# Semaphore waits on the tensor engine in the attention phase of a fused patch-embed, attention and mixture-of-experts kernel: idle and repeated waits dropped, and the projection semaphore renamed and extended

A Trainium2 kernel in raw Bass, reviewed for correctness before it was run.

## The reference

~~~python
import numpy as np
import jax
import jax.numpy as jnp
def _softmax(x, axis=-1):
    return jax.nn.softmax(x, axis=axis)
def _gelu(x):
    return jax.nn.gelu(x, approximate=True)
def _silu(x):
    return jax.nn.silu(x)
def _sigmoid(x):
    return jax.nn.sigmoid(x)
def _layernorm(x, axis=-1, eps=1e-05):
    m = jnp.mean(x, axis=axis, keepdims=True)
    v = jnp.var(x, axis=axis, keepdims=True)
    return (x - m) / jnp.sqrt(v + eps)
def _scatter_add(tgt, idx, src, axis=0):
    return tgt.at[idx].add(src)
def _segment_sum(src, seg, n):
    return jax.ops.segment_sum(src, seg, n)
kernel_name = 'mk_early_fusion_d1_tok_img768_r4_188ae3'
def setup_inputs(seed: int=0):
    np.random.seed(seed)
    _w = jnp.asarray
    def _rec_inputs():
        import jax
        import jax.numpy as jnp
        _rk = jax.random.key(seed)
        x = -0.000356955 + 1 * jax.random.normal(jax.random.fold_in(_rk, 1), (8, 3, 112, 112), jnp.float32)
        txt = -0.00143004 + 1.14228 * jax.random.normal(jax.random.fold_in(_rk, 2), (8, 128, 192), jnp.float32)
        return (x, txt)
    x, txt = _rec_inputs()
    def _L0_tok_setup():
        import jax, jax.numpy as jnp
        import numpy as np
        PATCH = 16
        POS_GRID = (14, 14)
        EMBED = 192
        C_IN = 3
        def _nearest_resize(x, out_h, out_w):
            _, _, h, w = x.shape
            ih = jnp.arange(out_h) * h // out_h
            iw = jnp.arange(out_w) * w // out_w
            return x[:, :, ih][:, :, :, iw]
        key = jax.random.key(seed)
        k1, k2, k3, k4, k5 = jax.random.split(key, 5)
        im = jax.random.normal(k1, (128, C_IN, 224, 224), dtype=jnp.float32)
        W = jax.random.normal(k2, (C_IN * PATCH * PATCH, EMBED), dtype=jnp.float32) * 0.02
        b = jax.random.normal(k3, (EMBED,), dtype=jnp.float32) * 0.02
        positions = jax.random.normal(k4, (1, EMBED, POS_GRID[0], POS_GRID[1]), dtype=jnp.float32)
        cls_embedding = jax.random.normal(k5, (1, 1, EMBED), dtype=jnp.float32)
        return {'im': im, 'W': W, 'b': b, 'positions': positions, 'cls_embedding': cls_embedding}
    _L0_tok_all = _L0_tok_setup()
    _L0_tok_in = {k: v for k, v in _L0_tok_all.items() if k in ('W', 'b', 'positions', 'cls_embedding')}
    del _L0_tok_all
    def _L0_attn_setup():
        import jax, jax.numpy as jnp
        import numpy as np
        import math
        B, S, E = (2, 512, 192)
        H = 12
        V = 50257
        EPS = 1e-05
        def _layernorm(x, w):
            mu = jnp.mean(x, axis=-1, keepdims=True)
            var = jnp.mean(jnp.square(x - mu), axis=-1, keepdims=True)
            return (x - mu) * jax.lax.rsqrt(var + EPS) * w
        key = jax.random.key(seed)
        ks = jax.random.split(key, 7)
        x = jax.random.normal(ks[0], (B, S, E), dtype=jnp.float32)
        e = jax.random.normal(ks[1], (B, S, E), dtype=jnp.float32)
        p = jax.random.normal(ks[2], (B, S, E), dtype=jnp.float32)
        ln_w = jnp.ones((E,), dtype=jnp.float32)
        W_qk = 0.02 * jax.random.normal(ks[3], (H, E), dtype=jnp.float32)
        W_o = 0.02 / math.sqrt(2 * 12) * jax.random.normal(ks[4], (E, H * E), dtype=jnp.float32)
        wte = 0.02 * jax.random.normal(ks[5], (V, E), dtype=jnp.float32)
        return {'x': x, 'e': e, 'p': p, 'ln_w': ln_w, 'W_qk': W_qk, 'W_o': W_o, 'wte': wte}
    _L0_attn_all = _L0_attn_setup()
    _L0_attn_in = {k: v for k, v in _L0_attn_all.items() if k in ('e', 'p', 'ln_w', 'W_qk', 'W_o', 'wte')}
    del _L0_attn_all
    def _L0_ffn_setup():
        import jax, jax.numpy as jnp
        import numpy as np
        DIM = 192
        HID = 128
        E = 16
        G = 8
        TOPK_G = 4
        TOPK_E = 4
        SCALE = 2.5
        B, S = (2, 512)
        key = jax.random.key(seed)
        ks = jax.random.split(key, 9)
        init = lambda k, shape: jax.random.normal(k, shape, dtype=jnp.float32) * 0.02
        z = lambda shape: jnp.zeros(shape, jnp.float32)
        return {'x': jax.random.normal(ks[0], (B, S, DIM), dtype=jnp.float32), 'gate_w': init(ks[1], (DIM, E)), 'gate_b': z((E,)), 'bias': z((E,)), 'Wu': init(ks[2], (E, DIM, HID)), 'bu': z((E, HID)), 'Wg': init(ks[3], (E, DIM, HID)), 'bg': z((E, HID)), 'Wd': init(ks[4], (E, HID, DIM)), 'bd': z((E, DIM)), 'sWu': init(ks[5], (DIM, HID)), 'sbu': z((HID,)), 'sWg': init(ks[6], (DIM, HID)), 'sbg': z((HID,)), 'sWd': init(ks[7], (HID, DIM)), 'sbd': z((DIM,))}
    _L0_ffn_all = _L0_ffn_setup()
    _L0_ffn_in = {k: v for k, v in _L0_ffn_all.items() if k in ('gate_w', 'gate_b', 'bias', 'Wu', 'bu', 'Wg', 'bg', 'Wd', 'bd', 'sWu', 'sbu', 'sWg', 'sbg', 'sWd', 'sbd')}
    del _L0_ffn_all
    return {'x': x, 'txt': txt, 'L0_tok_W': _L0_tok_in['W'], 'L0_tok_b': _L0_tok_in['b'], 'L0_tok_positions': _L0_tok_in['positions'], 'L0_tok_cls_embedding': _L0_tok_in['cls_embedding'], 'L0_attn_e': _L0_attn_in['e'], 'L0_attn_p': _L0_attn_in['p'], 'L0_attn_ln_w': _L0_attn_in['ln_w'], 'L0_attn_W_qk': _L0_attn_in['W_qk'], 'L0_attn_W_o': _L0_attn_in['W_o'], 'L0_attn_wte': _L0_attn_in['wte'], 'L0_ffn_gate_w': _L0_ffn_in['gate_w'], 'L0_ffn_gate_b': _L0_ffn_in['gate_b'], 'L0_ffn_bias': _L0_ffn_in['bias'], 'L0_ffn_Wu': _L0_ffn_in['Wu'], 'L0_ffn_bu': _L0_ffn_in['bu'], 'L0_ffn_Wg': _L0_ffn_in['Wg'], 'L0_ffn_bg': _L0_ffn_in['bg'], 'L0_ffn_Wd': _L0_ffn_in['Wd'], 'L0_ffn_bd': _L0_ffn_in['bd'], 'L0_ffn_sWu': _L0_ffn_in['sWu'], 'L0_ffn_sbu': _L0_ffn_in['sbu'], 'L0_ffn_sWg': _L0_ffn_in['sWg'], 'L0_ffn_sbg': _L0_ffn_in['sbg'], 'L0_ffn_sWd': _L0_ffn_in['sWd'], 'L0_ffn_sbd': _L0_ffn_in['sbd']}
def reference(x, txt, L0_tok_W, L0_tok_b, L0_tok_positions, L0_tok_cls_embedding, L0_attn_e, L0_attn_p, L0_attn_ln_w, L0_attn_W_qk, L0_attn_W_o, L0_attn_wte, L0_ffn_gate_w, L0_ffn_gate_b, L0_ffn_bias, L0_ffn_Wu, L0_ffn_bu, L0_ffn_Wg, L0_ffn_bg, L0_ffn_Wd, L0_ffn_bd, L0_ffn_sWu, L0_ffn_sbu, L0_ffn_sWg, L0_ffn_sbg, L0_ffn_sWd, L0_ffn_sbd):
    import jax
    import jax.numpy as jnp
    def _L0_tok_ref(im, W, b, positions, cls_embedding):
        import jax, jax.numpy as jnp
        import numpy as np
        PATCH = 16
        POS_GRID = (14, 14)
        EMBED = 192
        C_IN = 3
        def _nearest_resize(x, out_h, out_w):
            _, _, h, w = x.shape
            ih = jnp.arange(out_h) * h // out_h
            iw = jnp.arange(out_w) * w // out_w
            return x[:, :, ih][:, :, :, iw]
        B, C, H, Wd = im.shape
        ph, pw = (PATCH, PATCH)
        gh, gw = (H // ph, Wd // pw)
        patches = im.reshape(B, C, gh, ph, gw, pw)
        patches = patches.transpose(0, 2, 4, 1, 3, 5).reshape(B, gh * gw, C * ph * pw)
        pos = _nearest_resize(positions, gh, gw)
        pos = pos.reshape(1, EMBED, gh * gw).transpose(0, 2, 1)
        embeds = jnp.einsum('bsp,pd->bsd', patches, W) + b + pos
        cls_tok = jnp.broadcast_to(cls_embedding, (B, 1, EMBED))
        return jnp.concatenate((cls_tok, embeds), axis=1)
    def _L0_attn_ref(x, e, p, ln_w, W_qk, W_o, wte):
        import jax, jax.numpy as jnp
        import numpy as np
        import math
        B, S, E = (2, 512, 192)
        H = 12
        V = 50257
        EPS = 1e-05
        def _layernorm(x, w):
            mu = jnp.mean(x, axis=-1, keepdims=True)
            var = jnp.mean(jnp.square(x - mu), axis=-1, keepdims=True)
            return (x - mu) * jax.lax.rsqrt(var + EPS) * w
        xb, sb, eb = x.shape
        xn = _layernorm(x, ln_w)
        avg_wte = jnp.mean(wte, axis=0)
        Q = xn[:, None, :, :] * W_qk[None, :, None, :]
        attn = jnp.einsum('bhse,bhte->bhst', Q, Q) / math.sqrt(eb)
        causal = jnp.tril(jnp.ones((sb, sb), dtype=bool))
        attn = jnp.where(causal[None, None], attn, -jnp.inf)
        attn = jax.nn.softmax(attn, axis=-1)
        Vv = xn[:, None, :, :] - avg_wte[None, None, None, :]
        out = jnp.einsum('bhst,bhte->bhse', attn, Vv)
        N_reg = 1.0 / jnp.arange(1, sb + 1, dtype=jnp.float32)
        out = out * N_reg[None, None, :, None]
        out = out.transpose(0, 2, 1, 3).reshape(xb, sb, H * eb)
        out = out @ W_o.T
        return out
    def _L0_ffn_ref(x, gate_w, gate_b, bias, Wu, bu, Wg, bg, Wd, bd, sWu, sbu, sWg, sbg, sWd, sbd):
        import jax, jax.numpy as jnp
        import numpy as np
        DIM = 192
        HID = 128
        E = 16
        G = 8
        TOPK_G = 4
        TOPK_E = 4
        SCALE = 2.5
        B, S = (2, 512)
        orig_shape = x.shape
        xt = x.reshape(-1, DIM)
        T = xt.shape[0]
        scores = jax.nn.softmax(xt @ gate_w + gate_b, axis=-1)
        orig_scores = jax.lax.stop_gradient(scores)
        s = scores + bias[None, :]
        s3 = s.reshape(T, G, E // G)
        group_scores = jax.lax.top_k(s3, 2)[0].sum(-1)
        gidx = jax.lax.top_k(group_scores, TOPK_G)[1]
        gmask = jnp.any(jnp.arange(G)[None, None, :] == gidx[:, :, None], axis=1)
        s_masked = jnp.where(gmask[:, :, None], s3, -jnp.inf).reshape(T, E)
        _, idx = jax.lax.top_k(s_masked, TOPK_E)
        w = jnp.take_along_axis(orig_scores, idx, axis=1) * SCALE
        w_full = jnp.zeros((T, E), xt.dtype).at[jnp.arange(T)[:, None], idx].add(w)
        up = jax.nn.silu(jnp.einsum('td,edh->teh', xt, Wu) + bu)
        gt = jnp.einsum('td,edh->teh', xt, Wg) + bg
        act = up * gt * w_full[:, :, None]
        y = jnp.einsum('teh,ehd->td', act, Wd) + w_full @ bd
        sh = jax.nn.silu(xt @ sWu + sbu) * (xt @ sWg + sbg)
        y = y + sh @ sWd + sbd
        return y.reshape(orig_shape)
    h = _L0_tok_ref(x, L0_tok_W, L0_tok_b, L0_tok_positions, L0_tok_cls_embedding)
    h = jnp.concatenate([h, txt], axis=1)
    h = h + _L0_attn_ref(_layernorm(h, axis=-1), L0_attn_e, L0_attn_p, L0_attn_ln_w, L0_attn_W_qk, L0_attn_W_o, L0_attn_wte)
    h = h + _L0_ffn_ref(_layernorm(h, axis=-1), L0_ffn_gate_w, L0_ffn_gate_b, L0_ffn_bias, L0_ffn_Wu, L0_ffn_bu, L0_ffn_Wg, L0_ffn_bg, L0_ffn_Wd, L0_ffn_bd, L0_ffn_sWu, L0_ffn_sbu, L0_ffn_sWg, L0_ffn_sbg, L0_ffn_sWd, L0_ffn_sbd)
    return h
_drawn_inputs = setup_inputs
def setup_inputs(seed=0):
    import zlib
    import numpy as np
    out = dict(_drawn_inputs(seed))
    spreads = {'L0_attn_ln_w': (1.0, 0.6),
     'L0_ffn_gate_b': (0.0, 0.669),
     'L0_ffn_bias': (0.0, 0.1),
     'L0_ffn_bu': (0.0, 0.8),
     'L0_ffn_bg': (0.0, 0.8),
     'L0_ffn_bd': (0.0, 0.663),
     'L0_ffn_sbu': (0.0, 0.8),
     'L0_ffn_sbg': (0.0, 0.8),
     'L0_ffn_sbd': (0.0, 0.6)}
    factors = {'L0_tok_b': 6.029,
     'L0_attn_W_qk': 41.009,
     'L0_attn_W_o': 3.262,
     'L0_attn_wte': 64.0,
     'L0_ffn_gate_w': 3.406,
     'L0_ffn_Wu': 8.0,
     'L0_ffn_Wg': 8.0,
     'L0_ffn_Wd': 8.0,
     'L0_ffn_sWu': 6.964,
     'L0_ffn_sWg': 6.916,
     'L0_ffn_sWd': 6.476}
    for name, (base, spread) in spreads.items():
        noise = np.random.default_rng([zlib.crc32(name.encode()), seed]).standard_normal(out[name].shape)
        drawn = base * np.exp(spread * noise) if base else spread * noise
        out[name] = jnp.asarray(drawn.astype(out[name].dtype))
    for name, factor in factors.items():
        out[name] = (out[name] * factor).astype(out[name].dtype)
    return out
~~~

## The kernel before

This version passed the check below.

Parts that the change does not touch are left out, as marked.

~~~python
from contextlib import ExitStack
import concourse.bass as bass
from concourse import mybir
F32 = mybir.dt.float32
BF16 = mybir.dt.bfloat16
ALU = mybir.AluOpType
ACT = mybir.ActivationFunctionType
AX = mybir.AxisListType
P = 128
EPS = 1e-5
MASKED = -1e30
NEVER = -3e38
class Tally:
    def __init__(self, sem):
        self.sem, self.base, self.n = sem, 0, 0
    @property
    def at(self):
        return self.base + self.n
    def mark(self, ins):
        ins.then_inc(self.sem, 1)
        self.n += 1
    def restart(self, base):
        self.base, self.n = base, 0
def early_fusion_kernel(nc, x, txt, tok_W, tok_b, tok_pos, tok_cls, ln_w, W_qk, W_o, wte,
                        gate_w, gate_b, bias, Wu, bu, Wg, bg, Wd, bd, sWu, sbu, sWg, sbg, sWd, sbd, out):
    B, C, HI, WI = x.shape
    NTXT, E = txt.shape[1:]
    PS = 16
    G = HI // PS
    NIMG = 1 + G * G
    S = NIMG + NTXT
    TAIL = S - P
    NH = W_qk.shape[0]
    EB = E - P
    V = wte.shape[0]
    NE = Wu.shape[0]
    HID = Wu.shape[2]
    PAIRS = B // 2
    GRP = 4
    UPB = NH // GRP
    UPP = 2 * UPB
    SP = P + 64
    CW = 2 * S
    TT = 2 * TAIL
    COLS = [(0, P), (CW - P, P), (P, TT)]
    NCH = NH * E // P
    SCALE = float(E) ** -0.5
    KC = C * PS * PS // P
    BG = B * G
    WROWS = V // P
    WR = 49
    WREST = V - P * WROWS
    assert TAIL <= 64 and EB == 64 and HID == P and WROWS == WR * B and NH == GRP * UPB
    NT = 3 * PAIRS
    TG = NE // 2
    TOPK = 4
    ROUTE = 2.5
    NW = NE + 1
    with ExitStack() as ctx:
        def sb(name, shape, dt=F32):
            return ctx.enter_context(nc.sbuf_tensor(name, shape, dt))
        def sem(name):
            return ctx.enter_context(nc.semaphore(name))
        bank = [ctx.enter_context(nc.psum_tensor(f"bank{n}", [P, 512], F32)) for n in range(8)]
# ... lines 65 to 83 left out
        def part_of(area, at, *shape):
# ... lines 85 to 89 left out
            return area[0:shape[0], at:at + n].rearrange(f"p ({' '.join(names)}) -> p {' '.join(names)}", **dims)
        wo_raw = part_of(area_a, 0, P, 2, NCH, P)
        xpat = part_of(area_b, 0, BG, C, G, PS * PS)
        woT = sb("woT", [P, NCH, E])
        wqk = sb("wqk", [NH, E])
        w2a = sb("w2a", [P, NH])
# ... lines 96 to 106 left out
        R = sb("R", [P, NT, E])
# ... lines 108 to 125 left out
        pT1 = sb("pT1", [64, GRP, TAIL])
        oT = sb("oT", [P, NCH, CW])
        ximg = oT[0:BG].rearrange("p c t -> p (c t)")[:, 0:C * PS * WI].rearrange("p (c w) -> p c w", c=C)
        wacc = sb("wacc", [P, WR, E])
# ... lines 130 to 170 left out
        s_wops = sem("s_wops")
        s_woT = sem("s_woT")
        s_wqps = sem("s_wqps")
        s_w2 = sem("s_w2")
        var_ready = sem("var_ready")
        rstd_ready = sem("rstd_ready")
        xn_ready = sem("xn_ready")
        xnT_psum = sem("xnT_psum")
        xnT_ready = sem("xnT_ready")
        qa_ready = sem("qa_ready")
        qb_ready = sem("qb_ready")
        scores_main = sem("scores_main")
        scores_tail = sem("scores_tail")
        max_main = sem("max_main")
        max_tail = sem("max_tail")
        exp_main = sem("exp_main")
        exp_tail = sem("exp_tail")
        prob_main = sem("prob_main")
        prob_tail = sem("prob_tail")
        turned_main = sem("turned_main")
        turned_tail = sem("turned_tail")
        probT_main = sem("probT_main")
        probT_tail = sem("probT_tail")
        pv_done = sem("pv_done")
        ot_act = sem("ot_act")
        ot_dve = sem("ot_dve")
        wo_done = sem("wo_done")
        res_done = sem("res_done")
        wte_in = sem("wte_in")
        wte_rest = sem("wte_rest")
        wsum_ready = sem("wsum_ready")
        avg_psum = sem("avg_psum")
        avg_ready = sem("avg_ready")
        c_psum = sem("c_psum")
        xf_ready = sem("xf_ready")
        xfT_psum = sem("xfT_psum")
        xfT_act = sem("xfT_act")
        xfT_dve = sem("xfT_dve")
        gate_psum = sem("gate_psum")
        gate_ready = sem("gate_ready")
        nmx_ready = sem("nmx_ready")
        gexp = sem("gexp")
        wts_ready = sem("wts_ready")
        wT_psum = sem("wT_psum")
        wT_ready = sem("wT_ready")
        bias_psum = sem("bias_psum")
        bias_added = sem("bias_added")
        w_in = [sem("w_in0"), sem("w_in1")]
        up_ready = sem("up_ready")
        gt_ready = sem("gt_ready")
        silu_ready = sem("silu_ready")
# ... lines 222 to 227 left out
        WLOADS = 7
# ... lines 229 to 231 left out
        def _(sp):
# ... lines 233 to 238 left out
            TM = P - NIMG
# ... lines 240 to 277 left out
        def _(pool):
# ... lines 279 to 311 left out
            pool.wait_ge(pool_own, own.at)
            own.mark(pool.tensor_tensor(nregf[:, 1:2], nregf[:, 1:2], firsthalf[:], ALU.add))
            pool.wait_ge(pool_own, own.at)
            pool.memset(wts[:], 1.0).then_inc(s_const, 1)
# ... lines 316 to 321 left out
            def batch(i, b):
                bt = 2 * i + b
                rstd(2, 2 * bt + 1)
                rstd(2, 2 * bt + 2)
                pool.wait_ge(xnT_ready, 2 * bt + 2)
                pool.tensor_tensor(qb[:, b, 0, :], xb[:, b, :], w2b[:, 0:1].broadcast_to([64, SP]), ALU.mult)
                for h in range(1, NH):
                    last = pool.tensor_scalar(qb[:, b, h, :], xb[:, b, :], w2b[:, h:h + 1], None, ALU.mult)
                last.then_inc(qb_ready, 1)
            def add_rows(c):
                pool.wait_ge(wte_in, 16 * c)
                pool.dma_start(wacc[:], wte_v[bass.ds(c, 1)].rearrange("a p r e -> (a p) r e"),
                               accum_op=ALU.add, max_dma_last_dim=4 * WR * E // 6).then_inc(wte_in, 16)
            pool.wait_ge(s_w2, 2)
            batch(0, 0)
# ... lines 337 to 345 left out
        def _(act):
# ... lines 347 to 365 left out
            for g in range(G):
# ... lines 367 to 369 left out
                act.activation(patT[:, g % 2], bank[g % 2][:, 0:KC * BG].rearrange("p (k t) -> p k t", k=KC),
                               ACT.Copy).then_inc(s_patT, 1)
            def turn_out(b, bt):
                act.wait_ge(xnT_psum, bt + 1)
                act.activation(xa[:, b, :], bank[7][:, 0:SP], ACT.Copy).then_inc(xnT_ready, 1)
                act.activation(xb[:, b, :], bank[7][0:64, SP:2 * SP], ACT.Copy).then_inc(xnT_ready, 1)
            def exps(u, U):
                sl = u % 2
                act.wait_ge(max_main, U + 1)
                for j in range(GRP):
                    last = act.activation(pm[:, sl, j, :], bank[0][:, j * P:(j + 1) * P], ACT.Exp,
                                          bias=nmax[:, sl, j:j + 1], accum_out=psums[:, sl, j:j + 1])
                last.then_inc(exp_main, 1)
                act.wait_ge(max_tail, U + 1)
                for k in range(2):
                    last = act.activation(pt[:, sl, k, :], bank[1][:, k * S:(k + 1) * S], ACT.Exp,
                                          bias=nmax[:, sl, 4 + k:5 + k], accum_out=psums[:, sl, 4 + k:5 + k])
                last.then_inc(exp_tail, 1)
            def prob_out(u, U):
                act.wait_ge(turned_main, U + 1)
                at = 0 if u < UPB else TAIL
                act.activation(pT0[:, :, at:at + P], bank[2][:, :].rearrange("p (j t) -> p j t", j=GRP),
                               ACT.Copy).then_inc(probT_main, 1)
            def mix_out(u, U):
                g, b = u % UPB, u // UPB
                act.wait_ge(pv_done, 3 * U + 1)
                act.activation(oT[:, 6 * g:6 * g + 2, b * S:(b + 1) * S],
                               bank[4][:, 0:2 * S].rearrange("p (j t) -> p j t", j=2), ACT.Copy).then_inc(ot_act, 1)
            turn_out(0, 0)
            exps(0, 0)
            turn_out(1, 1)
            def pair(i, last):
                U = UPP * i
                for u in range(UPP - 1):
                    exps(u + 1, U + u + 1)
                    if u >= 1:
                        mix_out(u - 1, U + u - 1)
                    if u == 4 and not last:
                        turn_out(0, 2 * i + 2)
                    prob_out(u, U + u)
                mix_out(4, U + 4)
                prob_out(5, U + 5)
                if not last:
                    exps(0, U + 6)
                mix_out(5, U + 5)
                if not last:
                    turn_out(1, 2 * i + 3)
            with act.Fori(0, PAIRS - 1) as i:
# ... lines 418 to 443 left out
        def _(pe):
# ... lines 445 to 462 left out
                          skip_group_check=True)
                pe.matmul(o[0:BG, P:E], posx[0:64, 1, g].rearrange("p b h -> p (b h)"), ident[0:64, 0:64], start=False,
                          stop=True, skip_group_check=True).then_inc(s_embps, 1)
            patch_turn(0)
            pe.wait_ge(s_tokw, 32)
            pe.wait_ge(s_posx, 2)
            for g in range(G):
                if g + 1 < G:
                    patch_turn(g + 1)
                patch_embed(g)
            pe.wait_ge(s_small, 32)
            pe.transpose(bank[6][:, 0:NH], wqk[:, 0:P], ident[0:NH, 0:NH])
            pe.transpose(bank[6][0:64, NH:2 * NH], wqk[:, P:E], ident[0:NH, 0:NH]).then_inc(s_wqps, 1)
            pe.wait_ge(s_wo, 16 * 8)
            for c in range(NCH):
                if c >= 2:
                    pe.wait_ge(s_woT, c - 1)
                for part, rows in ((0, P), (1, 64)):
                    last = pe.transpose(bank[4 + c % 2][:, part * P:part * P + rows], wo_raw[0:rows, part, c, :],
                                        ident[0:rows, 0:rows])
                last.then_inc(s_wops, 1)
            def turn_in(b, bt):
                pe.wait_ge(xn_ready, bt + 1)
                pe.wait_ge(xnT_ready, 2 * bt)
                pe.transpose(bank[7][:, 0:P], xn[:, b, 0, 0:P], ident[:])
                pe.transpose(bank[7][:, P:SP], xn[0:64, b, 1, 0:P], ident[0:64, 0:64])
                pe.transpose(bank[7][0:64, SP:SP + P], xn[:, b, 0, P:E], ident[:])
                pe.transpose(bank[7][0:64, SP + P:2 * SP], xn[0:64, b, 1, P:E], ident[0:64, 0:64]).then_inc(xnT_psum, 1)
            def scores(u, U):
                g, b = u % UPB, u // UPB
                h = GRP * g
                if g == 0:
                    bt = U // UPB if isinstance(U, int) else None
                main = bank[0][:, :].rearrange("p (j t) -> p j t", j=GRP)
                pe.wait_ge(exp_main, U)
                pe.matmul(main, xa[:, b, 0:P], qa[:, b, h:h + GRP, 0:P], start=True, stop=False)
                pe.matmul(main, xb[:, b, 0:P], qb[:, b, h:h + GRP, 0:P], start=False, stop=False)
                pe.matmul(main, identb[:], cmask[:].rearrange("p (a t) -> p a t", a=1).broadcast_to([P, GRP, P]),
                          start=False, stop=True).then_inc(scores_main, 1)
                pe.wait_ge(exp_tail, U)
                for half in range(2):
                    o = bank[1][64 * half:64 * half + 64, 0:2 * S].rearrange("p (j t) -> p j t", j=2)
                    hh = h + 2 * half
                    pe.matmul(o, xa[:, b, P:SP], qa[:, b, hh:hh + 2, 0:S], start=True, stop=False)
                    pe.matmul(o, xb[:, b, P:SP], qb[:, b, hh:hh + 2, 0:S], start=False, stop=True)
                o = bank[1][:, 0:2 * S].rearrange("p (j t) -> p j t", j=2)[:, :, P:S]
                pe.matmul(o, identb[:], tmask[:, 0:TAIL].rearrange("p (a t) -> p a t", a=1).broadcast_to([P, 2, TAIL]),
                          start=False, stop=True, skip_group_check=True).then_inc(scores_tail, 1)
            def queries_in(bt):
                pe.wait_ge(qa_ready, bt + 1)
                pe.wait_ge(qb_ready, bt + 1)
            def turn_probs(u, U):
                sl = u % 2
                pe.wait_ge(prob_main, U + 1)
                pe.wait_ge(probT_main, U)
                for j in range(GRP):
                    last = pe.transpose(bank[2][:, j * P:(j + 1) * P], pm[:, sl, j, :], ident[:])
                last.then_inc(turned_main, 1)
                pe.wait_ge(prob_tail, U + 1)
                pe.wait_ge(probT_tail, 2 * U)
                for k in range(2):
                    pe.transpose(bank[3][:, k * P:(k + 1) * P], pt[:, sl, k, 0:P], ident[:])
                    last = pe.transpose(bank[3][0:TAIL, (2 + k) * P:(3 + k) * P], pt[:, sl, k, P:S], ident[:])
                last.then_inc(turned_tail, 1)
            def mix(u, U, i):
                b = u // UPB
                tl = slice(P, S) if b == 0 else slice(0, TAIL)
                pe.wait_ge(probT_main, U + 1)
                pe.wait_ge(probT_tail, 2 * U + 2)
                if u == 0:
                    pe.wait_ge(res_done, 3 * i)
                for q in range(2):
                    if q == 0:
                        pe.wait_ge(ot_act, U)
                    else:
                        pe.wait_ge(ot_dve, 2 * U)
                    o = bank[4 + q][:, 0:2 * S].rearrange("p (j t) -> p j t", j=2)
                    pe.matmul(o, xn[:, b, 0, 0:P], pT0[:, 2 * q:2 * q + 2, :], start=True, stop=True)
                    pe.matmul(o[:, :, tl], xn[0:TAIL, b, 1, 0:P], pT1[0:TAIL, 2 * q:2 * q + 2, :], start=False,
                              stop=True, skip_group_check=True).then_inc(pv_done, 1)
                for jj in range(2):
                    o = bank[6][64 * jj:64 * jj + 64, 0:2 * S].rearrange("p (q t) -> p q t", q=2)
                    pe.matmul(o, xn[:, b, 0, P:E], pT0[:, jj:GRP:2, :], start=True, stop=True)
                    last = pe.matmul(o[:, :, tl], xn[0:TAIL, b, 1, P:E], pT1[0:TAIL, jj:GRP:2, :], start=False,
                                     stop=True, skip_group_check=True)
                last.then_inc(pv_done, 1)
            def project(U):
                pe.wait_ge(ot_act, U + UPP)
                pe.wait_ge(ot_dve, 2 * (U + UPP))
                for t, (at, n) in enumerate(COLS):
                    o = bank[4][:, t * E:(t + 1) * E] if t < 2 else bank[5][0:TT, 0:E]
                    for c in range(NCH):
                        last = pe.matmul(o, oT[:, c, at:at + n], woT[:, c, :], start=(c == 0), stop=(c == NCH - 1))
                    if t >= 1:
                        last.then_inc(wo_done, 1)
            turn_in(0, 0)
            queries_in(0)
            scores(0, 0)
            turn_in(1, 1)
            def pair(i, last):
                U = UPP * i
                for u in range(UPP - 1):
                    if u + 1 == UPB:
                        queries_in(2 * i + 1)
                    scores(u + 1, U + u + 1)
                    if u >= 1:
                        mix(u - 1, U + u - 1, i)
                    if u == 4 and not last:
                        turn_in(0, 2 * i + 2)
                    turn_probs(u, U + u)
                mix(4, U + 4, i)
                turn_probs(5, U + 5)
                if not last:
                    queries_in(2 * i + 2)
                    scores(0, U + 6)
                mix(5, U + 5, i)
                project(U)
                if not last:
                    turn_in(1, 2 * i + 3)
            pe.wait_ge(s_woT, NCH)
            with pe.Fori(0, PAIRS - 1) as i:
                pair(i, False)
            pair(PAIRS - 1, True)
            pe.wait_ge(wsum_ready, 1)
            pe.matmul(bank[7][:, 0:1], wsum[:, 0:P], vmean[:], start=True, stop=True)
            pe.matmul(bank[7][0:64, 1:2], wsum[:, P:E], vmean[:], start=True, stop=True)
            pe.matmul(bank[7][64:P, 1:2], wsum[:, P:E], vmean[:], start=True, stop=True).then_inc(avg_psum, 1)
            pe.wait_ge(avg_ready, 1)
            for c in range(NCH):
                m = 0 if c % 3 < 2 else 1
                last = pe.matmul(bank[6][:, 0:E], avg[:, m:m + 1].broadcast_to([P, P]), woT[:, c, :],
                                 start=(c == 0), stop=(c == NCH - 1))
            last.then_inc(c_psum, 1)
            def turn_ffn(i):
                pe.wait_ge(xf_ready, i + 1)
                if i >= 2:
                    pe.wait_ge(xfT_act, i - 1)
                    pe.wait_ge(xfT_dve, i - 1)
                for t, (at, n) in enumerate(COLS):
                    pe.transpose(bank[i % 2][:, at:at + n], xf[0:n, i % 2, t, 0:P], ident[0:n, 0:n])
                    last = pe.transpose(bank[2 + i % 2][0:64, at:at + n], xf[0:n, i % 2, t, P:E], ident[0:n, 0:n])
                last.then_inc(xfT_psum, 1)
            def gate(i):
# ... lines 606 to 632 left out
            def down(n, st_, k):
                sl = n % 2
                pe.wait_ge(hid_ready, st_ + 1)
                for t, (at, rows) in enumerate(COLS):
                    if n >= 2 and t != 1:
                        pe.wait_ge(acc_done, 2 * (st_ - 1) - (1 if t == 0 else 0))
                    o = bank[4 + sl][:, t * E:(t + 1) * E] if t < 2 else bank[6 + sl][0:TT, 0:E]
                    last = pe.matmul(o, hidT[:, sl, at:at + rows], wdn[:, k, :], start=True, stop=True)
                    if t >= 1:
                        last.then_inc(down_done, 1)
            def expert_steps(n0, st0, j, first, last):
                count = PAIRS if first else 2 * PAIRS
                for m in range(count):
                    n, s_ = n0 + m, st0 + m
                    if not (last and m == count - 1):
                        if (n + 1) % PAIRS == 0:
                            k = ((n + 1) // PAIRS) % 2
                            if first:
                                pe.wait_ge(w_in[1], 16 * WLOADS)
                            elif k == 0:
                                pe.wait_ge(w_in[0], 16 * WLOADS * j + 32 * WLOADS)
                            else:
                                pe.wait_ge(w_in[1], 16 * WLOADS * j + 32 * WLOADS)
                        up_gate(n + 1, s_ + 1, ((n + 1) // PAIRS) % 2)
# ... lines 657 to 659 left out
            up_gate(0, 0, 0)
            expert_steps(0, 0, None, True, False)
            pe.wait_ge(wts_ready, 1)
            pe.wait_ge(acc_done, 2 * PAIRS)
# ... lines 664 to 677 left out
        def _(dve):
# ... lines 679 to 689 left out
            dve.wait_ge(s_pos, 32)
            for part, rows in ((0, P), (1, 64)):
                grid = posr[0:rows, part, :].rearrange("p (h a w c) -> p h a w c", h=G, a=2, c=2)
                for g in range(G):
                    src = grid[:, :, 0, g, 0].rearrange("p (a h) -> p a h", a=1).broadcast_to([rows, B, G])
                    last = dve.tensor_copy(posx[0:rows, part, g], src)
                last.then_inc(s_posx, 1)
            dve.wait_ge(s_const, 1)
            own.mark(dve.reciprocal(nreg[:], nregf[:]))
            dve.wait_ge(dve_own, own.at)
            own.mark(dve.tensor_scalar(nnreg[:], nreg[:], -1.0, None, ALU.mult))
            for g in range(G):
                dve.wait_ge(s_embps, g + 1)
                dve.tensor_copy(emb[:, g, :], bank[2 + g % 2][0:BG, 0:E]).then_inc(s_embsb, 1)
            dve.wait_ge(s_wqps, 1)
            link(dve.tensor_copy(w2a[:], bank[6][:, 0:NH]))
            link(dve.tensor_copy(w2b[:], bank[6][0:64, NH:2 * NH]))
            dve.scalar_tensor_tensor(out=w2a[:], in0=w2a[:], scalar=SCALE, in1=w2a[:], op0=ALU.mult,
                                     op1=ALU.mult).then_inc(s_w2, 1)
            dve.scalar_tensor_tensor(out=w2b[:], in0=w2b[:], scalar=SCALE, in1=w2b[:], op0=ALU.mult,
                                     op1=ALU.mult).then_inc(s_w2, 1)
            for c in range(NCH):
                dve.wait_ge(s_wops, c + 1)
                dve.tensor_copy(woT[:, c, :], bank[4 + c % 2][:, 0:E]).then_inc(s_woT, 1)
            dve.wait_ge(s_w2, 2)
            dve.wait_ge(s_text, 16 * 4 * B)
            dve.wait_ge(s_emb, 16 * B)
            dve.wait_ge(s_small, 32)
            def stats(tiles, count):
                n = len(tiles)
                for t, src in enumerate(tiles):
                    own.mark(dve.bn_stats(st[0:src.shape[0], t, :], src))
                dve.wait_ge(dve_own, own.at)
                dve.memset(pause[:], 0.0)
                for t, src in enumerate(tiles):
                    own.mark(dve.bn_aggr(mv[0:src.shape[0], t, :], st[0:src.shape[0], t, :]))
                dve.wait_ge(dve_own, own.at)
                dve.tensor_scalar(ve[:, 0:n], mv[:, 0:n, 1], EPS, None, ALU.add).then_inc(var_ready, 1)
                dve.wait_ge(rstd_ready, count)
            def normalise(b, bt, h):
                stats([h[:, 0, :], h[:, 1, :]], 2 * bt + 1)
                for t in range(2):
                    own.mark(dve.tensor_scalar(z1[:, t, :], h[:, t, :], mv[:, t, 0:1], rs[:, t:t + 1],
                                               ALU.subtract, ALU.mult))
                dve.wait_ge(dve_own, own.at)
                stats([z1[:, 0, :], z1[:, 1, :]], 2 * bt + 2)
                for t in range(2):
                    own.mark(dve.tensor_scalar(z2[:, t, :], z1[:, t, :], mv[:, t, 0:1], rs[:, t:t + 1],
                                               ALU.subtract, ALU.mult))
                dve.wait_ge(dve_own, own.at)
                dve.tensor_tensor(xn[:, b], z2[:], lnw[:].rearrange("p (a e) -> p a e", a=1).broadcast_to([P, 2, E]),
                                  ALU.mult).then_inc(xn_ready, 1)
            def queries(b, bt):
                dve.wait_ge(xnT_ready, 2 * bt + 2)
                for h in range(NH):
                    last = dve.tensor_scalar(qa[:, b, h, :], xa[:, b, :], w2a[:, h:h + 1], None, ALU.mult)
                last.then_inc(qa_ready, 1)
            def maxima(u, U):
# ... lines 748 to 754 left out
            def divide(u, U):
                sl = u % 2
                dve.wait_ge(exp_main, U + 1)
                dve.wait_ge(exp_tail, U + 1)
                link(dve.reciprocal(rsum[:], psums[:, sl, :]))
                dve.tensor_tensor(pm[:, sl], pm[:, sl],
                                  rsum[:, 0:GRP].rearrange("p (j a) -> p j a", a=1).broadcast_to([P, GRP, P]),
                                  ALU.mult).then_inc(prob_main, 1)
                dve.tensor_tensor(pt[:, sl], pt[:, sl],
                                  rsum[:, GRP:GRP + 2].rearrange("p (j a) -> p j a", a=1).broadcast_to([P, 2, S]),
                                  ALU.mult).then_inc(prob_tail, 1)
            def tails_out(u, U):
                at = P if u < UPB else 0
                dve.wait_ge(turned_tail, U + 1)
                for half in range(2):
                    src = bank[3][:, 0:2 * P].rearrange("p (k a t) -> p k a t", k=2, a=2)[:, :, half, 0:TAIL]
                    last = dve.tensor_copy(pT0[:, 2 * half:2 * half + 2, at:at + TAIL], src)
                last.then_inc(probT_tail, 1)
                for half in range(2):
                    src = bank[3][0:TAIL, 2 * P:4 * P].rearrange("p (k a t) -> p k a t", k=2, a=2)[:, :, half, 0:TAIL]
                    last = dve.tensor_copy(pT1[0:TAIL, 2 * half:2 * half + 2, :], src)
                last.then_inc(probT_tail, 1)
            def mix_out(u, U):
                g, b = u % UPB, u // UPB
                dve.wait_ge(pv_done, 3 * U + 2)
                dve.tensor_copy(oT[:, 6 * g + 3:6 * g + 5, b * S:(b + 1) * S],
                                bank[5][:, 0:2 * S].rearrange("p (j t) -> p j t", j=2)).then_inc(ot_dve, 1)
                dve.wait_ge(pv_done, 3 * U + 3)
                dve.tensor_copy(oT[:, 6 * g + 2:6 * g + 6:3, b * S:(b + 1) * S],
                                bank[6][:, 0:2 * S].rearrange("p (q t) -> p q t", q=2)).then_inc(ot_dve, 1)
            def residual(i):
                for t in range(3):
                    dve.wait_ge(wo_done, 2 * i + (1 if t < 2 else 2))
                    n, m = COLS[t][1], t // 2
                    src = bank[4][:, t * E:(t + 1) * E] if t < 2 else bank[5][0:n, 0:E]
                    old = hin[:, 2 * i + t, 0, :] if t < 2 else htail[0:n, i, :]
                    dve.scalar_tensor_tensor(out=R[0:n, 3 * i + t, :], in0=src, scalar=nreg[0:n, m:m + 1], in1=old,
                                             op0=ALU.mult, op1=ALU.add).then_inc(res_done, 1)
            normalise(0, 0, hin[:, 0])
            queries(0, 0)
            normalise(1, 1, hin[:, 1])
            maxima(0, 0)
            queries(1, 1)
            def pair(i, last):
                U = UPP * i
                for u in range(UPP - 1):
                    divide(u, U + u)
                    maxima(u + 1, U + u + 1)
                    if u >= 1:
                        mix_out(u - 1, U + u - 1)
                    tails_out(u, U + u)
                    if u == 3 and not last:
                        normalise(0, 2 * i + 2, hin[:, 2 * i + 2])
                    if u == 4 and not last:
                        queries(0, 2 * i + 2)
                divide(5, U + 5)
                mix_out(4, U + 4)
                tails_out(5, U + 5)
                if not last:
                    maxima(0, U + 6)
                mix_out(5, U + 5)
                if not last:
                    normalise(1, 2 * i + 3, hin[:, 2 * i + 3])
                else:
                    dve.wait_ge(wte_in, 16 * B)
                    dve.wait_ge(wte_rest, 16)
                    link(dve.tensor_reduce(wsum[:], wacc[:].rearrange("p r e -> p e r"), AX.X, ALU.add))
                    dve.tensor_tensor(wsum[:], wsum[:], wrest[:], ALU.add).then_inc(wsum_ready, 1)
                residual(i)
                if not last:
                    queries(1, 2 * i + 3)
            start = own.at
            per = UPP + 2 * 12
            with dve.Fori(0, PAIRS - 1) as i:
                own.restart(per * i + start)
                pair(i, False)
                assert own.n == per
            own.restart(start + per * (PAIRS - 1))
            pair(PAIRS - 1, True)
            def logits(i):
                dve.wait_ge(gate_psum, i + 1)
                dve.tensor_tensor(lg[:, 3 * i:3 * i + 2, :], bank[4][:, 0:2 * NE].rearrange("p (t e) -> p t e", t=2),
                                  gbb[:].rearrange("p (a e) -> p a e", a=1).broadcast_to([P, 2, NE]), ALU.add)
                dve.tensor_tensor(lg[0:TT, 3 * i + 2, :], bank[4][0:TT, 2 * NE:3 * NE], gbb[0:TT, :],
                                  ALU.add).then_inc(gate_ready, 1)
            dve.wait_ge(avg_psum, 1)
            dve.tensor_copy(avg[:], bank[7][:, 0:2]).then_inc(avg_ready, 1)
            dve.wait_ge(c_psum, 1)
            link(dve.tensor_copy(cbc[:], bank[6][:, 0:E]))
            dve.wait_ge(res_done, 3 * PAIRS)
            for i in range(PAIRS):
                tiles = [R[0:COLS[t][1], 3 * i + t, :] for t in range(3)]
                for t in range(3):
                    n, m = COLS[t][1], t // 2
                    own.mark(dve.scalar_tensor_tensor(out=tiles[t], in0=cbc[0:n, :], scalar=nnreg[0:n, m:m + 1],
                                                      in1=tiles[t], op0=ALU.mult, op1=ALU.add))
                dve.wait_ge(dve_own, own.at)
                stats(tiles, 2 * B + i + 1)
                if i >= 2:
                    dve.wait_ge(xfT_psum, i - 1)
                for t in range(3):
                    n = COLS[t][1]
                    last = dve.tensor_scalar(xf[0:n, i % 2, t, :], tiles[t], mv[0:n, t, 0:1], rs[0:n, t:t + 1],
                                             ALU.subtract, ALU.mult)
                last.then_inc(xf_ready, 1)
                dve.wait_ge(xfT_psum, i + 1)
                dve.tensor_copy(fb[:, i, :], bank[2 + i % 2][0:64, 0:CW]).then_inc(xfT_dve, 1)
                if i >= 1:
                    logits(i - 1)
            logits(PAIRS - 1)
            def rows(v, n):
                return v.rearrange("p (t a) -> p t a", a=1).broadcast_to([P, NT, n])
            dve.wait_ge(gate_ready, PAIRS)
            link(dve.tensor_reduce(mx[:], lg[:], AX.X, ALU.max))
            dve.tensor_tensor(lg[:], lg[:], rows(mx[:], NE), ALU.subtract).then_inc(nmx_ready, 1)
            dve.wait_ge(gexp, 1)
            link(dve.tensor_reduce(mx[:], sc[:], AX.X, ALU.add))
            link(dve.reciprocal(mx[:], mx[:]))
            link(dve.tensor_tensor(sc[:], sc[:], rows(mx[:], NE), ALU.mult))
            link(dve.tensor_tensor(sel[:], sc[:], rbias[:].rearrange("p (a e) -> p a e", a=1).broadcast_to([P, NT, NE]),
                                   ALU.add))
            link(dve.tensor_reduce(gs[:], sel[:].rearrange("p t (g a) -> p t g a", a=2), AX.X, ALU.add))
            def ranks(v, n, t):
                mine = v[:, t, :].rearrange("p (g a) -> p g a", a=1).broadcast_to([P, n, n])
# ... lines 879 to 881 left out
                link(dve.tensor_tensor(c, other, mine, ALU.is_equal))
                link(dve.tensor_tensor(c, c, before[:, 0:n, 0:n], ALU.mult))
                link(dve.tensor_tensor(a, a, c, ALU.add))
                link(dve.tensor_reduce(rank[:, t, 0:n], a, AX.X, ALU.add))
            for t in range(NT):
                ranks(gs, TG, t)
            link(dve.tensor_scalar(gs[:], rank[:, :, 0:TG], float(TOPK), None, ALU.is_lt))
            pairs = gs[:].rearrange("p t (g a) -> p t g a", a=1).broadcast_to([P, NT, TG, 2])
            link(dve.tensor_tensor(sel[:].rearrange("p t (g a) -> p t g a", a=2),
                                   sel[:].rearrange("p t (g a) -> p t g a", a=2), pairs, ALU.mult))
            link(dve.tensor_scalar(gs[:], gs[:], -1.0, -NEVER, ALU.add, ALU.mult))
            link(dve.tensor_tensor(sel[:].rearrange("p t (g a) -> p t g a", a=2),
                                   sel[:].rearrange("p t (g a) -> p t g a", a=2), pairs, ALU.add))
            for t in range(NT):
                ranks(sel, NE, t)
            link(dve.tensor_scalar(rank[:], rank[:], float(TOPK), ROUTE, ALU.is_lt, ALU.mult))
            dve.tensor_tensor(wts[:, :, 0:NE], rank[:], sc[:], ALU.mult).then_inc(wts_ready, 1)
            dve.wait_ge(wts_ready, 1)
            def fuse(n, st_):
# ... lines 901 to 905 left out
                dve.scalar_tensor_tensor(out=hidT[:, sl, 0:CW], in0=bank[2 + sl][:, 0:CW],
                                         scalar=bcol[:, (n // PAIRS) % 2, 1:2], in1=sil[:, sl, :], op0=ALU.add,
                                         op1=ALU.mult).then_inc(hid_ready, 1)
            def gather(n, st_, e):
                sl, i = n % 2, n % PAIRS
                for t in range(3):
                    rows_ = COLS[t][1]
                    if t != 1:
                        dve.wait_ge(down_done, 2 * st_ + (1 if t < 2 else 2))
                    src = bank[4 + sl][:, t * E:(t + 1) * E] if t < 2 else bank[6 + sl][0:TT, 0:E]
                    if t == 0:
                        dve.wait_ge(acc_done, 2 * (st_ - PAIRS + 1)) if n >= PAIRS else None
                    old = R[0:rows_, 3 * i + t, :]
                    last = dve.scalar_tensor_tensor(out=old, in0=src,
                                                    scalar=wts[0:rows_, 3 * i + t, bass.ds(e, 1)], in1=old,
                                                    op0=ALU.mult, op1=ALU.add)
                    if t >= 1:
                        last.then_inc(acc_done, 1)
# ... lines 924 to 934 left out
            for t in range(NT):
                dve.wait_ge(bias_psum, t + 1)
                dve.tensor_tensor(R[0:COLS[t % 3][1], t, :], bank[6 + t % 2][0:COLS[t % 3][1], 0:E],
                                  R[0:COLS[t % 3][1], t, :], ALU.add).then_inc(bias_added, 1)
            dve.wait_ge(bias_added, NT)
            def two_experts(j, last):
                for m in range(2 * PAIRS):
                    n, s_ = PAIRS + m, 2 * PAIRS * j + PAIRS + m
                    if m == PAIRS - 1:
                        dve.wait_ge(w_in[0], 16 * WLOADS * j + 32 * WLOADS)
                    if m == 2 * PAIRS - 1 and not last:
                        dve.wait_ge(w_in[1], 16 * WLOADS * j + 32 * WLOADS)
                    if not (last and m == 2 * PAIRS - 1):
                        fuse(n + 1, s_ + 1)
                    gather(n, s_, 2 * j + m // PAIRS)
# ... lines 950 to 952 left out
_INS = ['x', 'txt', 'L0_tok_W', 'L0_tok_b', 'L0_tok_positions', 'L0_tok_cls_embedding', 'L0_attn_ln_w', 'L0_attn_W_qk',
# ... lines 954 to 956 left out
_OUTS = [((8, 178, 192), 'float32')]
def kernel(**inputs):
# ... lines 959 to 964 left out
    for name in _INS:
        a = _np.ascontiguousarray(inputs[name])
        arrays[f"in_{name}_dram"] = a
        args.append(nc.dram_tensor(f"in_{name}_dram", a.shape, _mybir.dt.from_np(a.dtype), kind="ExternalInput").ap())
    for i, (shape, dtype) in enumerate(_OUTS):
        dt = _mybir.dt.from_np(_np.dtype(dtype))
        args.append(nc.dram_tensor(f"out_{i}_dram", shape, dt, kind="ExternalOutput").ap())
# ... lines 972 to 975 left out
~~~

## The change

The tensor engine's stream held waits for zero and waits that an earlier wait on the same engine already covers; the change takes them out. Score and transpose helpers skip their wait on the first unit. `turn_probs` relies on the waits in the preceding `mix`, and the first `mix` of a pair relies on the preceding `project`. `res_done` becomes `proj_read`, whose first increment comes from the last `woT` copy, so one wait of `3 * i + 1` guards the output banks in every pair, the first included.

~~~diff
--- before.py
+++ after.py
@@ -194,9 +194,9 @@
         pv_done = sem("pv_done")
         ot_act = sem("ot_act")
         ot_dve = sem("ot_dve")
         wo_done = sem("wo_done")
-        res_done = sem("res_done")
+        proj_read = sem("proj_read")
         wte_in = sem("wte_in")
         wte_rest = sem("wte_rest")
         wsum_ready = sem("wsum_ready")
         avg_psum = sem("avg_psum")
@@ -482,25 +482,26 @@
                                         ident[0:rows, 0:rows])
                 last.then_inc(s_wops, 1)
             def turn_in(b, bt):
                 pe.wait_ge(xn_ready, bt + 1)
-                pe.wait_ge(xnT_ready, 2 * bt)
+                if not isinstance(bt, int) or bt:
+                    pe.wait_ge(xnT_ready, 2 * bt)
                 pe.transpose(bank[7][:, 0:P], xn[:, b, 0, 0:P], ident[:])
                 pe.transpose(bank[7][:, P:SP], xn[0:64, b, 1, 0:P], ident[0:64, 0:64])
                 pe.transpose(bank[7][0:64, SP:SP + P], xn[:, b, 0, P:E], ident[:])
                 pe.transpose(bank[7][0:64, SP + P:2 * SP], xn[0:64, b, 1, P:E], ident[0:64, 0:64]).then_inc(xnT_psum, 1)
             def scores(u, U):
                 g, b = u % UPB, u // UPB
                 h = GRP * g
-                if g == 0:
-                    bt = U // UPB if isinstance(U, int) else None
                 main = bank[0][:, :].rearrange("p (j t) -> p j t", j=GRP)
-                pe.wait_ge(exp_main, U)
+                if not isinstance(U, int) or U:
+                    pe.wait_ge(exp_main, U)
                 pe.matmul(main, xa[:, b, 0:P], qa[:, b, h:h + GRP, 0:P], start=True, stop=False)
                 pe.matmul(main, xb[:, b, 0:P], qb[:, b, h:h + GRP, 0:P], start=False, stop=False)
                 pe.matmul(main, identb[:], cmask[:].rearrange("p (a t) -> p a t", a=1).broadcast_to([P, GRP, P]),
                           start=False, stop=True).then_inc(scores_main, 1)
-                pe.wait_ge(exp_tail, U)
+                if not isinstance(U, int) or U:
+                    pe.wait_ge(exp_tail, U)
                 for half in range(2):
                     o = bank[1][64 * half:64 * half + 64, 0:2 * S].rearrange("p (j t) -> p j t", j=2)
                     hh = h + 2 * half
                     pe.matmul(o, xa[:, b, P:SP], qa[:, b, hh:hh + 2, 0:S], start=True, stop=False)
@@ -513,14 +514,12 @@
                 pe.wait_ge(qb_ready, bt + 1)
             def turn_probs(u, U):
                 sl = u % 2
                 pe.wait_ge(prob_main, U + 1)
-                pe.wait_ge(probT_main, U)
                 for j in range(GRP):
                     last = pe.transpose(bank[2][:, j * P:(j + 1) * P], pm[:, sl, j, :], ident[:])
                 last.then_inc(turned_main, 1)
                 pe.wait_ge(prob_tail, U + 1)
-                pe.wait_ge(probT_tail, 2 * U)
                 for k in range(2):
                     pe.transpose(bank[3][:, k * P:(k + 1) * P], pt[:, sl, k, 0:P], ident[:])
                     last = pe.transpose(bank[3][0:TAIL, (2 + k) * P:(3 + k) * P], pt[:, sl, k, P:S], ident[:])
                 last.then_inc(turned_tail, 1)
@@ -529,14 +528,15 @@
                 tl = slice(P, S) if b == 0 else slice(0, TAIL)
                 pe.wait_ge(probT_main, U + 1)
                 pe.wait_ge(probT_tail, 2 * U + 2)
                 if u == 0:
-                    pe.wait_ge(res_done, 3 * i)
+                    pe.wait_ge(proj_read, 3 * i + 1)
                 for q in range(2):
-                    if q == 0:
-                        pe.wait_ge(ot_act, U)
-                    else:
-                        pe.wait_ge(ot_dve, 2 * U)
+                    if u >= 1:
+                        if q == 0:
+                            pe.wait_ge(ot_act, U)
+                        else:
+                            pe.wait_ge(ot_dve, 2 * U)
                     o = bank[4 + q][:, 0:2 * S].rearrange("p (j t) -> p j t", j=2)
                     pe.matmul(o, xn[:, b, 0, 0:P], pT0[:, 2 * q:2 * q + 2, :], start=True, stop=True)
                     pe.matmul(o[:, :, tl], xn[0:TAIL, b, 1, 0:P], pT1[0:TAIL, 2 * q:2 * q + 2, :], start=False,
                               stop=True, skip_group_check=True).then_inc(pv_done, 1)
@@ -578,9 +578,9 @@
                 mix(5, U + 5, i)
                 project(U)
                 if not last:
                     turn_in(1, 2 * i + 3)
-            pe.wait_ge(s_woT, NCH)
+            pe.wait_ge(s_woT, NCH - 1)
             with pe.Fori(0, PAIRS - 1) as i:
                 pair(i, False)
             pair(PAIRS - 1, True)
             pe.wait_ge(wsum_ready, 1)
@@ -709,9 +709,9 @@
             dve.scalar_tensor_tensor(out=w2b[:], in0=w2b[:], scalar=SCALE, in1=w2b[:], op0=ALU.mult,
                                      op1=ALU.mult).then_inc(s_w2, 1)
             for c in range(NCH):
                 dve.wait_ge(s_wops, c + 1)
-                dve.tensor_copy(woT[:, c, :], bank[4 + c % 2][:, 0:E]).then_inc(s_woT, 1)
+                dve.tensor_copy(woT[:, c, :], bank[4 + c % 2][:, 0:E]).then_inc(s_woT if c + 1 < NCH else proj_read, 1)
             dve.wait_ge(s_w2, 2)
             dve.wait_ge(s_text, 16 * 4 * B)
             dve.wait_ge(s_emb, 16 * B)
             dve.wait_ge(s_small, 32)
@@ -788,9 +788,9 @@
                     n, m = COLS[t][1], t // 2
                     src = bank[4][:, t * E:(t + 1) * E] if t < 2 else bank[5][0:n, 0:E]
                     old = hin[:, 2 * i + t, 0, :] if t < 2 else htail[0:n, i, :]
                     dve.scalar_tensor_tensor(out=R[0:n, 3 * i + t, :], in0=src, scalar=nreg[0:n, m:m + 1], in1=old,
-                                             op0=ALU.mult, op1=ALU.add).then_inc(res_done, 1)
+                                             op0=ALU.mult, op1=ALU.add).then_inc(proj_read, 1)
             normalise(0, 0, hin[:, 0])
             queries(0, 0)
             normalise(1, 1, hin[:, 1])
             maxima(0, 0)
@@ -840,9 +840,9 @@
             dve.wait_ge(avg_psum, 1)
             dve.tensor_copy(avg[:], bank[7][:, 0:2]).then_inc(avg_ready, 1)
             dve.wait_ge(c_psum, 1)
             link(dve.tensor_copy(cbc[:], bank[6][:, 0:E]))
-            dve.wait_ge(res_done, 3 * PAIRS)
+            dve.wait_ge(proj_read, 3 * PAIRS + 1)
             for i in range(PAIRS):
                 tiles = [R[0:COLS[t][1], 3 * i + t, :] for t in range(3)]
                 for t in range(3):
                     n, m = COLS[t][1], t // 2
~~~

## The check

The check is the build for the chip, then a run in the instruction-level simulator with its race detector on. The run must end, and the outputs must be finite and agree with the reference within bounds. The ways it can end:

A. it passes
B. a data race: two accesses to the same memory (SBUF, PSUM or DRAM) that nothing orders, a PSUM bank conflict among them
C. a semaphore race: a wait that different increments can meet, or an increment or clear that is not ordered with a wait and can change what the wait sees
D. deadlock or hang: instructions wait on each other for ever, whether the build finds the cycle, the simulator stops, or the run times out
E. NaN or inf turns up in an output or on the way
F. wrong values: finite, but they differ from the reference by more than the check allows
G. a read of memory that was never written or still holds another tile's data, or an access out of bounds
H. the build refuses the kernel: no space, an operand or instruction that the hardware rules do not allow, or a check of the builder such as low-precision accumulation
I. the chip stops the program with an error

## The review, before the run

**PSUM banks 2 and 3 (`turn_probs`).** PE writes them; ACT reads bank 2 (`probT_main`) and DVE reads bank 3 (`probT_tail`, two increments per unit). The direct waits are gone.
- PE runs `mix(u - 1, ...)` before `turn_probs(u, ...)` for u = 1 to 4, and `mix(4)` before `turn_probs(5)`. `mix(5)` comes before the next pair's `turn_probs(0)`.
- With unit number W for `turn_probs`, that `mix` has unit W−1. It waits `probT_main` ≥ W and `probT_tail` ≥ 2(W−1)+2 = 2W, which are exactly the removed values.
- For W = 0 the old waits were zero. The embedding reads of banks 2 and 3 precede the `woT` copies on DVE, so `s_woT` ≥ 17 covers them. Safe.

**Banks 4, 5 and 6 at `u == 0` of pair i ≥ 1.** The `ot_act` and `ot_dve` waits are now skipped. `project` of the previous pair waited `ot_act` ≥ U+UPP and `ot_dve` ≥ 2(U+UPP), with U that pair's base. Those are this pair's U and 2U. `project` then overwrites banks 4 and 5, and `residual` reads them with three increments. `pe.wait_ge(proj_read, 3 * i + 1)` needs 1 + 3i, which means all three reads of every earlier pair. Bank 6 is not touched by `project`, so the `ot_dve` wait covers it. Units with u ≥ 1 keep their waits.

**The same banks in the first pair.** NCH = 12·192/128 = 18.
- Copies c = 0 to 16 raise `s_woT` to 17; copy 17, out of bank 5, raises `proj_read` to 1.
- PE waits `s_woT` ≥ NCH−1 = 17 before the loop and `proj_read` ≥ 1 in the first `mix`, before it writes bank 4 or 5.
- In between, PE writes only banks 0 to 3.
- Inside the transpose loop the largest wait is c−1 = 16, below 17, so it can be met.
- Bank 6's `wqk` transposes are read by the `w2a` and `w2b` copies, earlier on DVE than the `woT` copies.

**`woT` data.** `project` reads all 18 slices. Slice 17 is ordered by the first `mix`'s wait on `proj_read`, on the same engine and earlier. The later use in the `c_psum` chain follows too.

**Counts.** `proj_read` gets 1 + 3·4 = 13 increments. DVE waits `3 * PAIRS + 1` = 13 before the FFN. PE's waits are 1, 4, 7 and 10. All increments come from DVE in one order, so no wait can be met by a different set. `s_woT` ends at 17, and no visible wait asks for 18.

**Deadlock.** Copy 17 needs `s_wops` ≥ 18, which PE has issued before it reaches the loop. The wait for pair i needs `residual(i − 1)`, as before, with the engine order unchanged.

**Skipped zero waits.** `if not isinstance(U, int) or U` drops only the literal zero. Loop expressions and the last pair's U = 18 keep the wait. `turn_in(1, 1)` still waits for 2. The dropped `bt` in `scores` was unused.

**`pT0`, `pT1`, `oT`.** Their overwrites wait on `turned_main`, `turned_tail` or `pv_done`, and these increments still come after the reading matmuls in PE order.

**DVE's own count.** No `own.mark` or `link` was added or removed, so `assert own.n == per` still holds.

**Shapes, dtypes and numerics.** No compute instruction changes.

The place that deserves the least trust is the rename together with the lowered total of `s_woT`. A leftover `res_done` in an unshown line would fail the build, and an unshown wait for `s_woT` ≥ 18 would hang. The visible users all agree. The visible reader of `wo_raw`, the other buffer of that stage, is PE, whose progress is signalled by `s_wops`.

Chances: A 92%, B 2%, C 1%, D 2%, E 0.3%, F 0.5%, G 0.2%, H 1.8%, I 0.2%.

Forecast: A

## The result

The version passed the check.

## Which parts matter

Each of these was run through the same check:

- the change without its part at lines 486 to 497 (from `pe.wait_ge(xnT_ready, 2 * bt)`) of the kernel before: passed the check
- the change without its part at lines 582 to 713 (from `pe.wait_ge(s_woT, NCH)`) of the kernel before: deadlocked ("DeadlockException: Deadlock detected! / simulate(): machine quiescent with 44 timeline(s) still parked — deadlock: /   core 0 I-2150: parked on SemWait { wait: SyncWait { sync_type: semaphore, id: 139, ant_name: Some("pv_done"), wait_mode: sem_ge_reg, wait_value: None, wait_reg: Some("DVE_tmp_2147") }, receive_overhead_ns: 7 }")

## Why

The version passed. The changed waits either asked for zero, were already implied by an earlier wait on the tensor engine, or had their numbers changed together with the increments that meet them.

**The projection semaphore.** `NCH` is 18, so the last `woT` copy is c = 17 and reads bank 5 (`bank[4 + c % 2]`). Its increment goes to `proj_read`, through `.then_inc(s_woT if c + 1 < NCH else proj_read, 1)`. `s_woT` therefore ends at 17, which `pe.wait_ge(s_woT, NCH - 1)` asks for. `proj_read` starts at 1 and gains three per `residual`, 13 in all. The tensor engine waits for 1, 4, 7 and 10, and the vector engine for `3 * PAIRS + 1` = 13.

The run without the part at lines 582 to 713 decides how tightly this is coupled. With that part undone, copy 17 goes back to `s_woT`, while the first `mix` still asks for `proj_read` ≥ 1.
- On the tensor engine, that wait in `mix(0, U, i)` at u = 1 of the first pair stands before the matmuls that raise `pv_done`.
- On the vector engine, `mix_out(0, U)` at u = 1 waits for `pv_done`. The only remaining increments of `proj_read`, in `residual(i)`, come later in that stream.

So the vector engine waits for the tensor engine's matmuls, and the tensor engine waits for a `residual` behind that wait. The message names a `pv_done` wait held in `DVE_tmp_2147`, which fits. It prints only one of 44 parked timelines, so the tensor engine's side of the cycle is read from the code.

Single slips here, all not run:
- `pe.wait_ge(s_woT, NCH)` kept with the new increment would ask for 18 of 17 and hang.
- `3 * i` kept with the seeded semaphore would ask `proj_read` for one read of bank 5 too few in each pair: copy 17 in the first, the last `residual` read in later ones. The `probT_tail` wait just before it is met by an increment that comes after that read in the vector engine's order, so whether the slip would fail is not known.

**Slice 17 of `woT`.** `project` reads it, and `s_woT` no longer covers it. The first `mix` waits for `proj_read` ≥ 1 earlier on the same engine, and that orders it.

**Banks 4, 5 and 6 at u = 0.** The `ot_act` and `ot_dve` waits sit under `if u >= 1:`. The previous pair's `project` already waited for `ot_act` ≥ U + UPP and `ot_dve` ≥ 2(U + UPP), which are this pair's U and 2U. `project` then writes banks 4 and 5, whose readers `proj_read` covers. It does not write bank 6.

**Banks 2 and 3.** `turn_probs` of unit W lost `probT_main` ≥ W and `probT_tail` ≥ 2W. For W ≥ 1 the tensor engine has just run `mix` of unit W−1, which waits for those same values. Moving that `mix` after `turn_probs` would remove this cover; from the second unit of a pair on, no other is seen for bank 2, which the scalar engine reads (not run). The reads of bank 3 come before the `prob_tail` increment in the vector engine's order. For W = 0 both waits were for zero.

**Waits on the first unit.** The run without the part at lines 486 to 497 passed. It restores the `xnT_ready` wait, the unused `bt` and the `exp_main` wait, so that part is not needed for correctness. The version passes without those zero waits too. The `exp_tail` guard lies outside those lines and was not taken out on its own.

**Not settled.** The `turn_probs`, `u >= 1` and `3 * PAIRS + 1` edits were not run separately. Their safety rests on the full pass and the counts above. No timing is shown, so any gain in speed is unknown.

## On a chip

No run on a chip is shown. The ordering of the reused banks rests on increments attached to the producing or reading instruction, which the Trainium skill's PSUM page says fire on completion. The same page says that two engines meeting in one bank and quadrant raise an error rather than wait, and that colliding reads can return wrong data even without the error, so a gap the simulator did not exercise could show there in either form.

## The review in hindsight

The forecast was right. The deciding step was the count: "`proj_read` gets 1 + 3·4 = 13 increments", set against waits of 1, 4, 7, 10 and 13, together with `s_woT` ending at 17 against a wait for 17. The second was finding, for each deleted wait that did not ask for zero, the earlier wait on the same engine with the same number: `mix` of unit W−1 for `turn_probs`, and `project` of the previous pair for `u == 0`.

The review placed least trust in the rename and the lowered `s_woT` total. The run that deadlocked lies in that area, though it fails on the `proj_read` side: the new wait in `mix` cannot be met without the seed from copy 17. The review's line that PE waits "`proj_read` ≥ 1 in the first `mix`" already contains that dependence. No real flaw is seen in the steps that can be checked against the printed code.

## What to carry to other kernels

When a wait is deleted because another covers it, name the covering wait on the same engine, put numbers into both, and check the first unit and the first trip separately. When an increment moves from one semaphore to another, recount both totals and every wait on either. An offset such as `+ 1` and the increment that pays for it belong together: with the increment taken back and the offset left, the run above deadlocked in the first pair.
